# A change to a kernel

A Trainium2 kernel in raw Bass. Each change is traced through the code before it is run; then its result is given, and at the end why.

## The inputs

From the reference program:

~~~python
kernel_name = 'mk_vit_tower_cls_d1_tok_img512_r4_f48026'
~~~

The reference program's inputs, by name, type and shape:

~~~text
x: float32 [8, 512, 64, 2]
cls_tok: float32 [1, 1, 128]
L0_tok_w1: float32 [64, 8]
L0_tok_w2: float32 [64, 8]
L0_tok_w3: float32 [64, 64]
L0_tok_w4: float32 [64, 8]
L0_tok_w5: float32 [64, 8]
L0_tok_w6: float32 [64, 64]
L0_tok_w7: float32 [64, 8]
L0_tok_w8: float32 [64, 8]
L0_tok_w9: float32 [64, 64]
L0_tok_w10: float32 [64, 8]
L0_tok_w11: float32 [64, 8]
L0_tok_w12: float32 [64, 64]
L0_tok_alpha: float32 [1]
L0_tok_gamma: float32 [1]
L0_attn_Wq: float32 [128, 512]
L0_attn_Wk: float32 [128, 512]
L0_attn_rel_content_bias: float32 [1, 8, 1, 64]
L0_ffn_Wr: float32 [128, 8]
L0_ffn_br: float32 [8]
L0_ffn_W1: float32 [8, 128, 512]
L0_ffn_b1: float32 [8, 512]
L0_ffn_W2: float32 [8, 512, 128]
L0_ffn_b2: float32 [8, 128]
~~~

## The kernel

This version passes the check below. Parts that the changes do not touch are left out, as marked.

~~~python
from contextlib import ExitStack
import numpy as np
import concourse.bass as bass
from concourse import mybir
B, L, C = 8, 512, 64
D = 2 * C
DQ = C // 8
ATT = 4
H, DK = 8, 64
DV = D // H
EX, F = 8, 512
P = 128
LT = L // P
FB = F // P
LN_EPS = 1e-5
F32 = mybir.dt.float32
F32R = mybir.dt.float32r
U32 = mybir.dt.uint32
ACT = mybir.ActivationFunctionType
ALU = mybir.AluOpType
AX_X = mybir.AxisListType.X
ROWS = 32
SHIFT = 3 * DQ
VW = C + 2
TOK = B * L + B
TILE = 256
HALF = TILE // P
THR = -(-TOK // TILE)
CAP = (THR + 1) * TILE
DUMMY = EX * CAP
RW = P + 2
NFULL = 2 * TOK // TILE
NT = NFULL + EX
NOWHERE = 1 << 20
STAGES = [max(0, 2 * L * (b + 1) - EX * (TILE - 1) + TILE - 1) // TILE for b in range(B - 1)] + [NFULL]
FW_B1, FW_W2, FW_B2 = F, F + FB, F + FB + F
FW = FW_B2 + D
FBUF, RBUF = 3, 6
C_ID, C_SEL, C_HALF, C_IOTA = 0, P, 3 * P, 4 * P
C_MQ, C_MK, C_ONE, C_NHALF = C_IOTA + EX, C_IOTA + EX + 1, C_IOTA + EX + 2, C_IOTA + EX + 3
C_OWN = C_NHALF + 1
C_ONES = C_OWN + ATT
C_W = C_ONES + P
R_LT, R_DOWN, R_ECAP = C_W, C_W + P, C_W + P + EX
R_THR = R_ECAP + EX
R_TRI = R_THR + THR
R_TILE = R_TRI + EX * EX
R_ID = R_TILE + NFULL
R_NOWHERE = R_ID + 2 * (B * LT + 1)
R_W = R_NOWHERE + HALF
# ... lines 51 to 54 left out
        for part in range(2):
# ... lines 56 to 82 left out
ELEMENT_KINDS = {"exp": LT, "tanh": 4 * LT}
RING = 4
LAG = 4
W_SLOTS = {"k": 1, "q": 1, "v": 1, "max": 1, "shift": 1, "norm": 1, "exp": 1, "tanh": 1, "ft": 1, "fu": 2, "fy": 1}
M_KINDS = ("xT", "tk", "tq", "g", "mix", "yT", "logits", "rank")
def parse(text):
    steps = []
    for w in text.split():
        k = w.rstrip("0123456789") if w != "ln1" else w
        steps.append((k, int(w[len(k):] or 0)))
    return steps
FIRST_HALF = parse("""
# ... lines 95 to 98 left out
TOKENS = parse("""
# ... lines 100 to 103 left out
HEADS = parse("""
    tk tq g0 g1 tanh0 tanh1 tanh2 tanh3 g2 tanh4 tanh5 tanh6 tanh7 g3 tanh8 tanh9 tanh10 tanh11
    g4 tanh12 tanh13 tanh14 tanh15 g5 tanh16 tanh17 tanh18 tanh19 g6 tanh20 tanh21 tanh22 tanh23
    g7 tanh24 tanh25 tanh26 tanh27 tanh28 tanh29 tanh30 tanh31
""")
ROUTE = parse("mix mid lnb yT logits topa topb topc topd rank pos")
SCHED = parse("scha schb schc schd")
CLASS = parse("cls0 clp0 cls1 cls2 clp2 cls3 clp3 cls4 cls5 clp5 cls6")
LENGTH = {"k": 2.5, "q": 2.0, "v": 1.5, "max": 0.8, "neg": 2.5, "shift": 3.5, "qshift": 3.0, "exp": 1.2, "norm": 2.0,
          "ln1": 5.0, "xT": 3.0, "xp": 3.0, "tk": 0.7, "tq": 1.0, "g": 1.0, "tanh": 1.2, "mix": 3.5, "mid": 5.0,
          "lnb": 4.0, "yT": 3.0, "logits": 4.0, "topa": 2.5, "topb": 2.5, "topc": 2.5, "topd": 3.0, "rank": 2.0, "pos": 1.5,
          "scha": 1.5, "schb": 1.5, "schc": 1.5, "schd": 1.5, "cls": 3.0, "clp": 1.0, "ft": 1.0, "fu": 2.5, "fy": 2.5}
LONG = {("v", 1): 3.0, ("max", 15): 2.5, ("exp", 15): 5.0}
def experts(first, end):
    steps = []
    for i in range(first, end + 2):
        steps += [("ft", i)] * (i < end) + [("fu", i - 1)] * (first <= i - 1 < end) + [("fy", i - 2)] * (first <= i - 2)
    return steps
def length(s):
    return LONG.get(s[:2], LENGTH[s[0]])
def weave(*streams):
    timed = []
    for k, (steps, n, start, end) in enumerate(streams):
        total, at = sum(map(length, steps)), 0.0
        for s in steps:
            timed.append((start + (end - start) * at / total, k, (*s, n)))
            at += length(s)
    return [s for _, _, s in sorted(timed, key=lambda x: x[:2])]
def plan():
    steps = [(k, i, 0) for k, i in FIRST_HALF]
    for b in range(B):
        streams = [(HEADS, b, 0.0, 1.0)]
        if b > 0:
            streams.append((ROUTE + SCHED * (b > 1), b - 1, 0.085, 0.62))
# ... lines 138 to 141 left out
        if b == B - 1:
            streams.append((CLASS, B, 0.64, 0.98))
# ... lines 144 to 166 left out
    def use():
        nonlocal full
        u = waiting.pop(0)
        out.extend(full + [("use", u[1], u[2], u[0])])
        full = [("read", u[1], u[2], u[0])] * ((u[1] + 1) % ELEMENT_KINDS[u[0]] == 0)
        if u[0] == "exp":
            out.extend(full)
            full = []
# ... lines 175 to 191 left out
PLAN = plan()
def places():
    w, e, m, nw, ne, nm = {}, {}, {}, 0, 0, 0
    for s in PLAN:
        w[s], e[s], m[s] = nw, ne, nm
        nw += W_SLOTS.get(s[0], 0)
        ne += s[0] in ELEMENT_KINDS
        nm += s[0] in M_KINDS
    return w, e, m
W_AT, E_AT, M_AT = places()
def slot(s, j=0):
    return (W_AT[s] + j) % RING
def eslot(s):
    return E_AT[s] % RING
def tile(t):
    return slice(t * P, (t + 1) * P)
def build(nc, A):
    with ExitStack() as ctx:
        def sb(name, shape, dt=F32):
            return ctx.enter_context(nc.sbuf_tensor(name, shape, dt))
        def sem(name):
            return ctx.enter_context(nc.semaphore(name))
        con = sb("con", [P, R_W])
# ... lines 215 to 219 left out
        biasT = sb("biasT", [DK, H])
        clsr = sb("clsr", [B, D])
        clsx = sb("clsx", [B, D])
        hc = sb("hc", [B, D])
        mh, ml = sb("mh", [P, H, P], F32R), sb("ml", [P, H, P], F32R)
# ... lines 225 to 227 left out
        kc = sb("kc", [DK, H])
        cc = sb("cc", [P, 24])
# ... lines 230 to 238 left out
        ot = sb("ot", [P, ATT, L])
        AT = sb("AT", [P, 2, L])
        h1 = sb("h1", [P, B, LT, D])
        x = sb("x", [P, LT, D])
        xT, yT = sb("xT", [P, 2, L]), sb("yT", [P, L])
        xh, xl = sb("xh", [P, 2, L], F32R), sb("xl", [P, 2, L], F32R)
        vz = sb("vz", [P, 2, LT, H, P], F32R)
        gf = sb("gf", [P, L])
        gh, gl = sb("gh", [P, 2, L], F32R), sb("gl", [P, 2, L], F32R)
        tk, tq = sb("tk", [P, 2, L]), sb("tq", [P, L])
        colc = sb("colc", [P, B])
        sm = sb("sm", [P, 160])
# ... lines 251 to 259 left out
        sd = sb("sd", [1, 1024])
        sched = sb("sched", [1, 2 * NT], U32)
        beyond = sb("beyond", [1, EX], U32)
        zc, oc = sb("zc", [B, 2, D]), sb("oc", [B, D])
# ... lines 264 to 267 left out
        yb = sb("yb", [P, HALF, D])
        ys = sb("ys", [P, 2, HALF, D])
        blank = sb("blank", [P, HALF, RW])
        Xs = nc.dram_tensor("Xs", [DUMMY + TILE, RW], F32).ap()
        fwd = nc.dram_tensor("fwd", [EX, P, FW], F32).ap()
        Z = nc.dram_tensor("Z", [2 * TOK, D], F32).ap()
        W = ctx.enter_context(nc.psum_tensor("W", [P, RING, L], F32))
        AC = ctx.enter_context(nc.psum_tensor("AC", [P, 2, L], F32))
        M = ctx.enter_context(nc.psum_tensor("M", [P, L], F32))
        Y = ctx.enter_context(nc.psum_tensor("Y", [P, L], F32))
        ident = con[:, C_ID:C_ID + P]
        ones = con[:, C_ONES:C_ONES + P]
        zb = vz[:].bitcast(F32).rearrange("p a t h c -> p (a t h c)").rearrange("p (b t s d) -> p b t s d", b=B, t=LT, s=2)
        wqT, wkT = (ot[0:DK, 2 * k:2 * k + 2, :].rearrange("p a (h d) -> p (a h) d", d=P) for k in range(2))
        m32 = (h1[:, 0, :, :], h1[:, 1, :, :])
        FIRST = ((con[:, 0:C_W], A["consts"][:, 0:C_W]), (wqk[:], A["wqk"]), (wv[:], A["wv"]))
        SMALL = ((wqT, A["wqT"]), (wkT, A["wkT"]), (wr[:], A["wr"]), (brb[:], A["brb"]), (ag[:], A["ag"]),
                 (biasT[:], A["biasT"]), (clsr[:], A["cls"]), (yT[:], A["wk"]), (con[:, C_W:R_W], A["consts"][:, C_W:R_W]))
        first_in, consts_in, xin_ready = sem("first_in"), sem("consts_in"), sem("xin_ready")
        pool_set, blank_ready, blank_done = sem("pool_set"), sem("blank_ready"), sem("blank_done")
        setup_pe, setup_dve, setup_act, setup_pool = sem("setup_pe"), sem("setup_dve"), sem("setup_act"), sem("setup_pool")
        w_ready = sem("w_ready")
        w_read = [sem(f"w_read{i}") for i in range(RING)]
        m_ready, m_read = sem("m_ready"), sem("m_read")
# ... lines 292 to 297 left out
        x_ready, vz_hi, vz_ready, xp_ready = sem("x_ready"), sem("vz_hi"), sem("vz_ready"), sem("xp_ready")
        g_ready, ck_ready, col_ready = sem("g_ready"), sem("ck_ready"), sem("col_ready")
# ... lines 300 to 308 left out
        ys_ready, out_done = sem("ys_ready"), [sem(f"out_done{k}") for k in range(RING)]
        z_in = [sem(f"z_in{b}") for b in range(B + 1)]
        sum_ready = sem("sum_ready")
        chain = sem("chain")
        def wait(eng, s, k):
            if k > 0:
                eng.wait_ge(s, k)
        def wait_full(eng, s, j=0):
            wait(eng, w_ready, W_AT[s] + j + 1)
        def wait_read(eng, s, j=0, before=0):
            wait(eng, w_read[slot(s, j)], (W_AT[s] + j) // RING + 1 - before)
        def wait_e(eng, sm_, s, before=0):
            wait(eng, sm_, E_AT[s] + 1 - before)
        def wait_m(eng, s):
            wait(eng, m_ready, M_AT[s] + 1)
        def wait_m_read(eng, s, before=0):
            wait(eng, m_read, M_AT[s] + 1 - before)
        XC, BK, TCC, CCX, T1, LOGIT = 0, 1, 2, 3, 4, 5
        VAR, RSTD, MV, BN = 8, 9, 10, 12
        S_BN, S_MV, S_VE, S_RS = (0, 64), (24, 88), (32, 96), (36, 100)
        S_DEN, S_ST, S_SX, S_SB, S_R = 40, 48, 50, 52, 104
        nhalf = con[:, C_NHALF:C_NHALF + 1]
        urep, rrep, grep = tq[:, 0:P], tk[:, 0, 0:P], tk[:, 0, P:2 * P]
        block = ctx.enter_context(nc.Block())
        @block.sync
        def _(sp):
# ... lines 335 to 347 left out
            def tile_rows(i):
                k = i % RBUF
                if i >= RBUF:
                    sp.wait_ge(sc_done[k], 16 * HALF * (i // RBUF))
                row = sp.value_load(sched[0:1, NT + i:NT + i + 1], min_val=0, max_val=DUMMY)
                sp.dma_start(fr[:, k, :, :], Xs[bass.ds(row, TILE), :].rearrange("(h p) c -> p h c", p=P)
                             ).then_inc(fr_in[k], 16)
            def tile_weights(i):
                k = i % FBUF
                if i >= FBUF:
                    wait_read(sp, ("fy", i - FBUF, B))
                if i < NFULL:
                    ex = sp.value_load(sched[0:1, i:i + 1], min_val=0, max_val=EX - 1)
                    src = fwd[bass.ds(ex, 1), :, :].rearrange("a p c -> p (a c)")
                else:
                    src = fwd[i - NFULL, :, :]
                sp.dma_start(fw[:, k, :], src).then_inc(fw_in[k], 16)
            def blanks():
                for ex in range(EX):
                    row = sp.value_load(beyond[0:1, ex:ex + 1], min_val=0, max_val=DUMMY - TILE)
                    sp.dma_start(Xs[bass.ds(row, TILE), :].rearrange("(h p) c -> p h c", p=P), blank[:]
                                 ).then_inc(blank_done, 16)
                sp.wait_ge(blank_done, 16 * EX)
            for s in PLAN:
# ... lines 372 to 390 left out
                elif kind == "sum":
                    if i == 0:
                        for k in range(RBUF):
                            sp.wait_ge(sc_done[k], 16 * HALF * ((NT - 1 - k) // RBUF + 1))
                    if i < B:
                        src = Z[2 * L * i:2 * L * (i + 1), :].rearrange("(t p s) d -> p t s d", p=P, s=2)
                        sp.dma_start(zb[:, i, :, :, :], src).then_inc(z_in[i], 16)
                    else:
                        sp.dma_start(zc[:], Z[2 * L * B:2 * TOK, :].rearrange("(b s) d -> b s d", s=2)).then_inc(z_in[i], 16)
            for k in range(RING):
                sp.wait_ge(out_done[k], 16 * ((B - k) // RING + 1))
        @block.gpsimd
        def _(pool):
# ... lines 404 to 415 left out
            def rstd(n, k):
                wait(pool, (var1_ready, var2_ready)[k], n + 1)
                g.tensor_tensor(sm[:, S_RS[k]:S_RS[k] + LT], sm[:, S_VE[k]:S_VE[k] + LT], nhalf.to_broadcast([P, LT]),
                                ALU.pow).then_inc((rstd1_ready, rstd2_ready)[k], 1)
# ... lines 420 to 441 left out
            def second_copy(n):
                wait(pool, row_ready, n + 1)
                if n > 0:
                    pool.wait_ge(xs_done[n - 1], 16 * 2 * LT)
                g.tensor_copy(rows[:, 1, :, 0:P], rows[:, 0, :, 0:P])
                for k in range(2):
                    at = R_ID + k * (B * LT + 1) + n * LT
                    ins = g.tensor_copy(rows[:, k, :, P:P + 1].rearrange("p t c -> p (t c)").bitcast(U32), con[:, at:at + LT])
                ins.then_inc(copy_ready, 1)
            def scatter_rows(n):
                wait(pool, copy_ready, n + 1 + (n == B - 1))
                wait(pool, pos_ready, n + 1 + (n == B - 1))
                for k in range(2):
                    for t in range(LT):
                        g.indirect_dma_start(Xs, bass.IndirectOffsetOnAxis(ap=posu[:, k, t:t + 1], axis=0),
                                             rows[:, k, t, :], None).then_inc(xs_done[n], 16)
# ... lines 458 to 502 left out
        def _(act):
            a = nc.scalar
            act.wait_ge(first_in, 16 * len(FIRST))
            def elements(s):
                kind = s[0]
                k, es = slot(s), eslot(s)
                fn, scale = {"exp": (ACT.Exp, float(DQ) ** -0.5), "tanh": (ACT.Tanh, 0.5)}[kind]
                wait_full(act, s)
                wait_e(act, parts_ready, s, RING)
                a.activation(e[:, es, :], W[:, k, :], fn, scale=scale)
                wait_e(act, parts_used, s, RING)
                a.activation(eh[:, es, :], W[:, k, :], fn, scale=scale).then_inc(w_read[k], 1)
            for s in PLAN:
                kind, i, n = s[:3]
# ... lines 517 to 540 left out
                elif kind == "q":
                    wait_full(act, s)
                    wait_read(act, ("k", 0, n))
                    a.copy(trnd[:], W[:, slot(s), :]).then_inc(rounded, 1)
                elif kind == "shift":
                    wait_full(act, s)
                    a.copy(trnd[:], W[:, slot(s), :]).then_inc(rounded, 1)
                elif kind == "xT":
                    wait_m(act, s)
                    wait(act, col_ready, n - 1)
                    a.activation(xT[:, n % 2, :], M[:], ACT.Identity, accum_out=sm[:, S_SX + n % 2:S_SX + n % 2 + 1]
                                 ).then_inc(m_read, 1)
                elif kind == "tk":
                    wait_m(act, s)
                    a.activation(tk[:, n % 2, :], M[:], ACT.Tanh, scale=0.5, bias=cc[:, BK:BK + 1]).then_inc(m_read, 1)
                elif kind == "tq":
                    wait_m(act, s)
                    wait(act, col_ready, n)
                    a.activation(tq[:], M[:], ACT.Tanh, scale=0.5).then_inc(m_read, 1)
                elif kind == "g":
                    wait_m(act, s)
                    wait(act, g_ready, n * H + i)
                    a.activation(gf[:], M[:], ACT.Identity, bias=u[:, i:i + 1]).then_inc(m_read, 1)
                elif kind == "yT":
                    wait_m(act, s)
                    a.copy(yT[:], M[:]).then_inc(m_read, 1)
                elif kind == "logits":
                    wait(act, logits_ready, n + 1)
                    a.activation(pr[:, 0, :, :], rt[:, 0, :, :], ACT.Exp).then_inc(ex_ready, 1)
                elif kind == "fu":
                    if i >= 2:
# ... lines 572 to 580 left out
                elif kind == "sum":
                    act.wait_ge(sum_ready, i + 1)
                    if i < B:
                        dst = A["out"][i, 1:L + 1, :].rearrange("(t p) d -> p t d", p=P)
                        act.dma_start(dst, e[:, i % RING, :].rearrange("p (t d) -> p t d", d=D)).then_inc(out_done[i % RING], 16)
                    else:
                        act.dma_start(A["out"][:, 0, :], oc[:]).then_inc(out_done[i % RING], 16)
        @block.vector
        def _(dve):
            v = nc.vector
            links = [0]
            def link(ins):
                links[0] += 1
                ins.then_inc(chain, 1)
                dve.wait_ge(chain, links[0])
            def moments(src, tiles, r, bn, mv, ve, signal):
                for t in range(tiles):
                    ins = v.bn_stats(bn[0:r, 6 * t:6 * t + 6], src(t))
                link(ins)
                for t in range(tiles):
                    ins = v.bn_aggr(mv[0:r, 2 * t:2 * t + 2], bn[0:r, 6 * t:6 * t + 6])
                link(ins)
                v.tensor_scalar(ve[0:r, 0:tiles], mv[0:r, 1:2 * tiles:2], LN_EPS, None, ALU.add).then_inc(signal, 1)
            def normalise(src, dst, tiles, r, mv, rs):
                for t in range(tiles):
                    ins = v.tensor_scalar(dst(t), src(t), mv[0:r, 2 * t:2 * t + 1], rs[0:r, t:t + 1],
                                          ALU.subtract, ALU.mult)
                return ins
            def less_maximum(r, T, signal):
                r0_, mxs = rt[0:r, 0, 0:T, :], sm[0:r, S_R:S_R + T]
                link(v.tensor_reduce(mxs, r0_, AX_X, ALU.max))
                v.tensor_tensor(r0_, r0_, mxs.unsqueeze(2).to_broadcast([r, T, EX]), ALU.subtract
                                ).then_inc(signal, 1)
            def shares(r, T):
                p1, den = pr[0:r, 0, 0:T, :], sm[0:r, S_R:S_R + T]
                link(v.tensor_reduce(den, p1, AX_X, ALU.add))
                link(v.reciprocal(den, den))
                link(v.tensor_tensor(p1, p1, den.unsqueeze(2).to_broadcast([r, T, EX]), ALU.mult))
            def best(r, T, k, weight):
                p, r1_, den = pr[0:r, k, 0:T, :], rt[0:r, 1, 0:T, :], sm[0:r, S_R:S_R + T]
                down = con[0:r, R_DOWN:R_DOWN + EX].unsqueeze(1).to_broadcast([r, T, EX])
                if k == 1:
                    link(v.scalar_tensor_tensor(p, one[0:r, 0, 0:T, :], -2.0, pr[0:r, 0, 0:T, :], ALU.mult, ALU.add))
                link(v.tensor_reduce(weight, p, AX_X, ALU.max))
                link(v.tensor_tensor(r1_, p, weight.unsqueeze(2).to_broadcast([r, T, EX]), ALU.is_equal))
                link(v.tensor_tensor(r1_, r1_, down, ALU.mult))
                link(v.tensor_reduce(den, r1_, AX_X, ALU.max))
                link(v.tensor_tensor(one[0:r, k, 0:T, :], down, den.unsqueeze(2).to_broadcast([r, T, EX]), ALU.is_equal))
            def either(r, T):
                return v.tensor_tensor(am[0:r, 0:T, :], one[0:r, 0, 0:T, :], one[0:r, 1, 0:T, :], ALU.add)
            def positions(r, T):
                r4 = rt[0:r, 0:2, 0:T, :]
                pos = sm[0:r, S_R:S_R + 2 * T].rearrange("p (k t) -> p k t", k=2)
                for k in range(2):
                    ins = v.tensor_tensor(rt[0:r, k, 0:T, :], one[0:r, k, 0:T, :], rk[0:r, 0:T, :], ALU.mult)
                link(ins)
                link(v.tensor_reduce(pos, r4, AX_X, ALU.add))
                v.tensor_copy(posu[0:r, :, 0:T], pos).then_inc(pos_ready, 1)
            def ecap(r, T):
                return con[0:r, R_ECAP:R_ECAP + EX].unsqueeze(1).to_broadcast([r, T, EX])
            dve.wait_ge(first_in, 16 * len(FIRST))
            dve.wait_ge(pool_set, 1)
            def setup(k):
                if k == 0:
# ... lines 645 to 647 left out
                    for k in range(2):
                        v.tensor_scalar(m32[k], AC[:, k, :].rearrange("p (h d) -> p h d", h=4), float(DK) ** -0.5, None,
                                        ALU.mult)
# ... lines 651 to 653 left out
                    normalise(lambda t: clsr[:], lambda t: clsx[:], 1, B, cc[:, MV:MV + 2], cc[:, RSTD:RSTD + 1]
                              ).then_inc(setup_dve, 1)
                elif k == 1:
                    v.tensor_copy(mh[:, 0:4, :], m32[0])
                    link(v.tensor_copy(mh[:, 4:8, :], m32[1]))
                    v.tensor_tensor(ml[:, 0:4, :], m32[0], mh[:, 0:4, :], ALU.subtract)
                    v.tensor_tensor(ml[:, 4:8, :], m32[1], mh[:, 4:8, :], ALU.subtract).then_inc(setup_dve, 1)
                    dve.wait_ge(setup_pe, 3)
                    v.tensor_copy(cc[:, XC:XC + 1], M[:, 0:1]).then_inc(setup_dve, 1)
                elif k == 2:
                    dve.wait_ge(setup_pe, 4)
                    v.tensor_copy(kc[:], M[0:DK, 0:H]).then_inc(setup_dve, 1)
                elif k == 3:
# ... lines 667 to 669 left out
                    v.tensor_tensor(grep.rearrange("p (h d) -> p h d", h=H),
                                    M[:, H:2 * H].unsqueeze(2).to_broadcast([P, H, DV]),
                                    u[:].unsqueeze(2).to_broadcast([P, H, DV]), ALU.add).then_inc(setup_dve, 1)
# ... lines 673 to 719 left out
            def schedule(part, b):
                first, end = STAGES[b - 1], STAGES[b]
                N = end - first
# ... lines 723 to 758 left out
            def split(s):
                es = eslot(s)
                wait_read(dve, s)
                wait_e(dve, parts_used, s, RING)
                v.tensor_tensor(el[:, es, :], e[:, es, :], eh[:, es, :], ALU.subtract).then_inc(parts_ready, 1)
            for s in PLAN:
# ... lines 765 to 829 left out
                elif kind == "xp":
                    wait_m_read(dve, ("xT", 0, n))
                    link(v.tensor_copy(xh[:, n % 2, :], xT[:, n % 2, :]))
                    v.tensor_tensor(xl[:, n % 2, :], xT[:, n % 2, :], xh[:, n % 2, :], ALU.subtract).then_inc(xp_ready, 1)
                    sx, sb_ = (sm[:, k + n % 2:k + n % 2 + 1] for k in (S_SX, S_SB))
                    link(v.tensor_tensor(sb_, sx, cc[:, XC:XC + 1], ALU.add))
                elif kind == "tk":
                    wait_m_read(dve, s)
                    v.tensor_scalar(tk[:, n % 2, :], tk[:, n % 2, :], cc[:, XC:XC + 1], sm[:, S_SB + n % 2:S_SB + n % 2 + 1], ALU.mult, ALU.add
                                    ).then_inc(ck_ready, 1)
                elif kind == "tq":
                    wait_m_read(dve, s)
                    links[0] += 1
                    v.tensor_tensor_reduce(out=tq[:], in0=tq[:], in1=xT[:, n % 2, :], scale=1.0, scalar=0.0, op0=ALU.mult,
                                           op1=ALU.add, accum_out=sm[:, S_ST:S_ST + 1]).then_inc(chain, 1)
                    dve.wait_ge(chain, links[0])
                    v.tensor_scalar(colc[:, n:n + 1], sm[:, S_ST:S_ST + 1], sm[:, S_SX + n % 2:S_SX + n % 2 + 1], None, ALU.add
                                    ).then_inc(col_ready, 1)
                    if n == B - 1:
                        dve.wait_ge(col_ready, B)
                elif kind == "g":
                    wait_m_read(dve, s)
                    if i >= 2:
                        wait_full(dve, ("tanh", (i - 1) * LT - 1, n))
                    link(v.tensor_copy(gh[:, i % 2, :], gf[:]))
                    v.tensor_tensor(gl[:, i % 2, :], gf[:], gh[:, i % 2, :], ALU.subtract).then_inc(g_ready, 1)
                elif kind == "mid":
                    wait_m(dve, ("mix", 0, n))
                    hf = h1[:, n, :, :].rearrange("p t d -> p (t d)")
                    v.tensor_tensor(hf, M[:], hf, ALU.add).then_inc(m_read, 1)
                    wait_m_read(dve, ("mix", 0, n))
                    moments(lambda t: h1[:, n, t, :], LT, P, sm[:, S_BN[1]:], sm[:, S_MV[1]:], sm[:, S_VE[1]:],
                            var2_ready)
# ... lines 863 to 906 left out
                elif kind == "fy":
                    wait_full(dve, s)
                    if i >= 2:
                        dve.wait_ge(sc_done[(i - 2) % RBUF], 16 * HALF * ((i - 2) // RBUF + 1))
                    wait(dve, ys_ready, i)
                    b2 = fw[:, i % FBUF, FW_B2:FW_B2 + D].unsqueeze(1).to_broadcast([P, HALF, D])
                    v.tensor_tensor(yb[:], W[:, slot(s), 0:TILE].rearrange("p (h d) -> p h d", h=HALF), b2, ALU.add
                                    ).then_inc(w_read[slot(s)], 1)
                    wait_read(dve, s)
                    cw = fr[:, i % RBUF, :, P + 1:P + 2].to_broadcast([P, HALF, D])
                    v.tensor_tensor(ys[:, i % 2, :, :], yb[:], cw, ALU.mult).then_inc(ys_ready, 1)
                elif kind == "sum":
                    dve.wait_ge(z_in[i], 16)
                    if i < B:
                        o = e[:, i % RING, :].rearrange("p (t d) -> p t d", d=D)
                        z, h = zb[:, i, :, :, :], h1[:, i, :, :]
                    else:
                        o, z, h = oc[:].unsqueeze(1), zc[:].unsqueeze(1), hc[:].unsqueeze(1)
                    if RING <= i < B:
                        dve.wait_ge(out_done[i % RING], 16)
                    link(v.tensor_tensor(o, z[:, :, 0, :], z[:, :, 1, :], ALU.add))
                    v.tensor_tensor(o, o, h, ALU.add).then_inc(sum_ready, 1)
        @block.tensor
        def _(pe):
            mm, tr = nc.tensor.matmul, nc.tensor.transpose
            def setup(k):
                if k == 0:
                    pe.wait_ge(consts_in, 16 * len(SMALL))
                    for h in range(H):
                        ins = mm(AC[:, h // 4, (h % 4) * P:(h % 4 + 1) * P], wqT[:, h, :], wkT[:, h, :],
                                 start=True, stop=True)
                    ins.then_inc(setup_pe, 1)
                    for h in range(H):
                        ins = mm(M[:, h:h + 1], wkT[:, h, :], biasT[:, h:h + 1], start=True, stop=True)
                    ins.then_inc(setup_pe, 1)
                elif k == 1:
                    pe.wait_ge(setup_dve, 1)
                    mm(M[:, 0:1], clsx[0:1, :], ident[0:1, 0:1], start=True, stop=True).then_inc(setup_pe, 1)
                elif k == 2:
                    pe.wait_ge(setup_dve, 3)
                    for h in range(H):
                        ins = mm(M[0:DK, h:h + 1], yT[:, h * DK:(h + 1) * DK], cc[:, XC:XC + 1], start=True, stop=True)
                    ins.then_inc(setup_pe, 1)
                elif k == 3:
                    pe.wait_ge(setup_dve, 4)
                    for h in range(H):
                        mm(M[:, h:h + 1], wqT[:, h, :], kc[:, h:h + 1], start=True, stop=True)
                    for h in range(H):
                        ins = mm(M[:, H + h:H + h + 1], m32[h // 4][:, h % 4, :], cc[:, XC:XC + 1], start=True, stop=True)
                    ins.then_inc(setup_pe, 1)
                elif k == 4:
                    pe.wait_ge(setup_dve, 5)
                    mm(M[:, 0:1], urep, cc[:, XC:XC + 1], start=True, stop=True)
                    mm(M[:, 1:2], grep, cc[:, XC:XC + 1], start=True, stop=True).then_inc(setup_pe, 1)
                else:
                    pe.wait_ge(setup_dve, 6)
# ... lines 963 to 976 left out
            def three(out, a, b, start, stop):
                mm(out, a[0], b[0], start=start, stop=False)
                mm(out, a[0], b[1], start=False, stop=False)
                return mm(out, a[1], b[0], start=False, stop=stop)
            def use(s):
# ... lines 982 to 991 left out
                else:
                    head, t = divmod(i, LT)
                    first, last = head % 4 == 0 and t == 0, head % 4 == 3 and t == LT - 1
                    if first:
                        wait(pe, t_read[head // 4], n)
                        wait(pe, vz_ready, n + 1)
                    values = vz[:, n % 2, t, head, :]
# ... lines 999 to 1001 left out
            for s in PLAN:
# ... lines 1003 to 1050 left out
                elif kind == "xT":
                    wait(pe, x_ready, n + 1)
                    for t in range(LT):
                        ins = tr(M[:, tile(t)], x[:, t, :], ident)
                    ins.then_inc(m_ready, 1)
                elif kind == "tk":
                    wait(pe, xp_ready, n + 1)
                    three(M[:], (rreph[:], rrepl[:]), xa, True, True).then_inc(m_ready, 1)
                elif kind == "tq":
                    three(M[:], (greph[:], grepl[:]), xa, True, True).then_inc(m_ready, 1)
                elif kind == "g":
                    three(M[:], (mh[:, i, :], ml[:, i, :]), xa, True, True).then_inc(m_ready, 1)
                elif kind == "tanh":
                    h, t = divmod(i, LT)
                    wait(pe, g_ready, n * H + h + 1)
                    three(w, (xa[0][:, tile(t)], xa[1][:, tile(t)]), (gh[:, h % 2, :], gl[:, h % 2, :]), True, True
                          ).then_inc(w_ready, 1)
                elif kind == "mix":
                    for k in range(2):
                        wait(pe, t_read[k], n + 1)
                    wait(pe, ck_ready, n + 1)
                    for t in range(LT):
                        mm(M[:, tile(t)], AT[:, 0, tile(t)], con[:, C_SEL:C_SEL + P], start=True, stop=False)
# ... lines 1074 to 1115 left out
def kernel(**inputs):
# ... lines 1117 to 1120 left out
    def tok(k):
        return i[f"L0_tok_w{k}"]
# ... lines 1123 to 1129 left out
    xT = i["x"].transpose(0, 3, 2, 1).reshape(B, D, L)
    Wq, Wk = i["L0_attn_Wq"], i["L0_attn_Wk"]
    W1, W2, b1, b2 = i["L0_ffn_W1"], i["L0_ffn_W2"], i["L0_ffn_b1"], i["L0_ffn_b2"]
# ... lines 1133 to 1153 left out
    A = {k: nc.dram_tensor(f"in_{k}", a.shape, F32, kind="ExternalInput").ap() for k, a in arrays.items()}
    A["out"] = nc.dram_tensor("out_0", (B, L + 1, D), F32, kind="ExternalOutput").ap()
# ... lines 1156 to 1159 left out
~~~

## The check

Each version is built for the chip and then run in the instruction-level simulator with its race detector on. The run must end, and the outputs must be finite and agree with the reference within bounds. A version can fail by a data race, a semaphore race, a deadlock, NaN or inf, wrong values, a read of memory that it has not written, or a refusal by the build. The simulator fills memory that was never written with NaN and refuses most reads of bytes that still belong to an earlier tile.

## Change 1, to the kernel above

~~~diff
--- before.py
+++ after.py
@@ -84,7 +84,7 @@
 RING = 4
 LAG = 4
 W_SLOTS = {"k": 1, "q": 1, "v": 1, "max": 1, "shift": 1, "norm": 1, "exp": 1, "tanh": 1, "ft": 1, "fu": 2, "fy": 1}
-M_KINDS = ("xT", "tk", "tq", "g", "mix", "yT", "logits", "rank")
+M_KINDS = ("xT", "tk", "tq", "qp", "kp", "mix", "yT", "logits", "rank")
 def parse(text):
     steps = []
     for w in text.split():
@@ -101,16 +101,13 @@
     exp0 exp1 exp2 exp3 exp4 exp5 exp6 exp7 exp8 exp9 exp10 exp11 exp12 exp13 exp14 exp15
     norm0 norm1 norm2 norm3 ln1 xT xp
 """)
-HEADS = parse("""
-    tk tq g0 g1 tanh0 tanh1 tanh2 tanh3 g2 tanh4 tanh5 tanh6 tanh7 g3 tanh8 tanh9 tanh10 tanh11
-    g4 tanh12 tanh13 tanh14 tanh15 g5 tanh16 tanh17 tanh18 tanh19 g6 tanh20 tanh21 tanh22 tanh23
-    g7 tanh24 tanh25 tanh26 tanh27 tanh28 tanh29 tanh30 tanh31
-""")
+HEADS = parse("tk tq qp0 kp0 qp1 kp1 " + " ".join(
+    " ".join(f"tanh{8 * j + i}" for i in range(8)) + (f" qp{j + 2} kp{j + 2} " if j < 2 else " ") for j in range(4)))
 ROUTE = parse("mix mid lnb yT logits topa topb topc topd rank pos")
 SCHED = parse("scha schb schc schd")
 CLASS = parse("cls0 clp0 cls1 cls2 clp2 cls3 clp3 cls4 cls5 clp5 cls6")
 LENGTH = {"k": 2.5, "q": 2.0, "v": 1.5, "max": 0.8, "neg": 2.5, "shift": 3.5, "qshift": 3.0, "exp": 1.2, "norm": 2.0,
-          "ln1": 5.0, "xT": 3.0, "xp": 3.0, "tk": 0.7, "tq": 1.0, "g": 1.0, "tanh": 1.2, "mix": 3.5, "mid": 5.0,
+          "ln1": 5.0, "xT": 3.0, "xp": 3.0, "tk": 0.7, "tq": 1.0, "qp": 1.0, "kp": 1.0, "tanh": 1.2, "mix": 3.5, "mid": 5.0,
           "lnb": 4.0, "yT": 3.0, "logits": 4.0, "topa": 2.5, "topb": 2.5, "topc": 2.5, "topd": 3.0, "rank": 2.0, "pos": 1.5,
           "scha": 1.5, "schb": 1.5, "schc": 1.5, "schd": 1.5, "cls": 3.0, "clp": 1.0, "ft": 1.0, "fu": 2.5, "fy": 2.5}
 LONG = {("v", 1): 3.0, ("max", 15): 2.5, ("exp", 15): 5.0}
@@ -120,6 +117,8 @@
         steps += [("ft", i)] * (i < end) + [("fu", i - 1)] * (first <= i - 1 < end) + [("fy", i - 2)] * (first <= i - 2)
     return steps
 def length(s):
+    if s[0] == "tanh":
+        return 2 * LENGTH["tanh"] * (s[1] % 2)
     return LONG.get(s[:2], LENGTH[s[0]])
 def weave(*streams):
     timed = []
@@ -219,13 +218,15 @@
         ag = sb("ag", [P, 2])
         biasT = sb("biasT", [DK, H])
         clsr = sb("clsr", [B, D])
-        clsx = sb("clsx", [B, D])
         hc = sb("hc", [B, D])
-        mh, ml = sb("mh", [P, H, P], F32R), sb("ml", [P, H, P], F32R)
+        clsx = hc
+        wqh, wql = sb("wqh", [P, H * DK], F32R), sb("wql", [P, H * DK], F32R)
+        wkh, wkl = sb("wkh", [P, H * DK], F32R), sb("wkl", [P, H * DK], F32R)
+        bias2 = sb("bias2", [P, H // 2])
         u = sb("u", [P, H])
         rreph, rrepl = sb("rreph", [P, P], F32R), sb("rrepl", [P, P], F32R)
         greph, grepl = sb("greph", [P, P], F32R), sb("grepl", [P, P], F32R)
-        kc = sb("kc", [DK, H])
+        kc, qc = sb("kc", [DK, H]), sb("qc", [DK, H])
         cc = sb("cc", [P, 24])
         xin = sb("xin", [P, L])
         trnd = sb("trnd", [P, L], F32R)
@@ -240,11 +241,12 @@
         AT = sb("AT", [P, 2, L])
         h1 = sb("h1", [P, B, LT, D])
         x = sb("x", [P, LT, D])
-        xT, yT = sb("xT", [P, 2, L]), sb("yT", [P, L])
+        xT, yT = sb("xT", [P, L]), sb("yT", [P, L])
         xh, xl = sb("xh", [P, 2, L], F32R), sb("xl", [P, 2, L], F32R)
         vz = sb("vz", [P, 2, LT, H, P], F32R)
         gf = sb("gf", [P, L])
-        gh, gl = sb("gh", [P, 2, L], F32R), sb("gl", [P, 2, L], F32R)
+        qh, ql = sb("qh", [P, 2, L], F32R), sb("ql", [P, 2, L], F32R)
+        kh, kl = sb("kh", [P, 2, L], F32R), sb("kl", [P, 2, L], F32R)
         tk, tq = sb("tk", [P, 2, L]), sb("tq", [P, L])
         colc = sb("colc", [P, B])
         sm = sb("sm", [P, 160])
@@ -257,15 +259,13 @@
         rk = sb("rk", [P, LT, EX])
         rt = sb("rt", [P, 3, LT, EX])
         posu = sb("posu", [P, 2, LT], U32)
-        sd = sb("sd", [1, 1024])
+        sd = sb("sd", [1, 5 * EX + NFULL * (EX + 3)])
         sched = sb("sched", [1, 2 * NT], U32)
         beyond = sb("beyond", [1, EX], U32)
-        zc, oc = sb("zc", [B, 2, D]), sb("oc", [B, D])
         fw = sb("fw", [P, FBUF, FW])
         fr = sb("fr", [P, RBUF, HALF, RW])
         fx = sb("fx", [P, 2, TILE])
         hs = sb("hs", [P, 2, FB, TILE])
-        yb = sb("yb", [P, HALF, D])
         ys = sb("ys", [P, 2, HALF, D])
         blank = sb("blank", [P, HALF, RW])
         Xs = nc.dram_tensor("Xs", [DUMMY + TILE, RW], F32).ap()
@@ -275,14 +275,16 @@
         AC = ctx.enter_context(nc.psum_tensor("AC", [P, 2, L], F32))
         M = ctx.enter_context(nc.psum_tensor("M", [P, L], F32))
         Y = ctx.enter_context(nc.psum_tensor("Y", [P, L], F32))
+        zc, oc = ot[0:B, 0, 0:2 * D].rearrange("p (s d) -> p s d", s=2), AT[0:B, 0, 0:D]
         ident = con[:, C_ID:C_ID + P]
         ones = con[:, C_ONES:C_ONES + P]
         zb = vz[:].bitcast(F32).rearrange("p a t h c -> p (a t h c)").rearrange("p (b t s d) -> p b t s d", b=B, t=LT, s=2)
         wqT, wkT = (ot[0:DK, 2 * k:2 * k + 2, :].rearrange("p a (h d) -> p (a h) d", d=P) for k in range(2))
-        m32 = (h1[:, 0, :, :], h1[:, 1, :, :])
+        wq32 = h1[:, 0, :, :].rearrange("p t d -> p (t d)")
         FIRST = ((con[:, 0:C_W], A["consts"][:, 0:C_W]), (wqk[:], A["wqk"]), (wv[:], A["wv"]))
         SMALL = ((wqT, A["wqT"]), (wkT, A["wkT"]), (wr[:], A["wr"]), (brb[:], A["brb"]), (ag[:], A["ag"]),
-                 (biasT[:], A["biasT"]), (clsr[:], A["cls"]), (yT[:], A["wk"]), (con[:, C_W:R_W], A["consts"][:, C_W:R_W]))
+                 (biasT[:], A["biasT"]),
+                 (bias2[0:DK, :], A["biasT"][:, 0:H:2]), (bias2[DK:P, :], A["biasT"][:, 1:H:2]), (clsr[:], A["cls"]), (yT[:], A["wk"]), (con[:, C_W:R_W], A["consts"][:, C_W:R_W]))
         first_in, consts_in, xin_ready = sem("first_in"), sem("consts_in"), sem("xin_ready")
         pool_set, blank_ready, blank_done = sem("pool_set"), sem("blank_ready"), sem("blank_done")
         setup_pe, setup_dve, setup_act, setup_pool = sem("setup_pe"), sem("setup_dve"), sem("setup_act"), sem("setup_pool")
@@ -296,7 +298,7 @@
         rounded, shift_rows, shift_ready, v1_hi = sem("rounded"), sem("shift_rows"), sem("shift_ready"), sem("v1_hi")
         var1_ready, rstd1_ready, var2_ready, rstd2_ready = sem("var1"), sem("rstd1"), sem("var2"), sem("rstd2")
         x_ready, vz_hi, vz_ready, xp_ready = sem("x_ready"), sem("vz_hi"), sem("vz_ready"), sem("xp_ready")
-        g_ready, ck_ready, col_ready = sem("g_ready"), sem("ck_ready"), sem("col_ready")
+        qk_ready, ck_ready, col_ready = sem("g_ready"), sem("ck_ready"), sem("col_ready")
         row_ready, copy_ready = sem("row_ready"), sem("copy_ready")
         logits_ready, ex_ready = sem("logits_ready"), sem("ex_ready")
         route_ready, pos_ready = sem("route_ready"), sem("pos_ready")
@@ -396,7 +398,7 @@
                         src = Z[2 * L * i:2 * L * (i + 1), :].rearrange("(t p s) d -> p t s d", p=P, s=2)
                         sp.dma_start(zb[:, i, :, :, :], src).then_inc(z_in[i], 16)
                     else:
-                        sp.dma_start(zc[:], Z[2 * L * B:2 * TOK, :].rearrange("(b s) d -> b s d", s=2)).then_inc(z_in[i], 16)
+                        sp.dma_start(zc, Z[2 * L * B:2 * TOK, :].rearrange("(b s) d -> b s d", s=2)).then_inc(z_in[i], 16)
             for k in range(RING):
                 sp.wait_ge(out_done[k], 16 * ((B - k) // RING + 1))
         @block.gpsimd
@@ -506,7 +508,7 @@
             def elements(s):
                 kind = s[0]
                 k, es = slot(s), eslot(s)
-                fn, scale = {"exp": (ACT.Exp, float(DQ) ** -0.5), "tanh": (ACT.Tanh, 0.5)}[kind]
+                fn, scale = {"exp": (ACT.Exp, float(DQ) ** -0.5), "tanh": (ACT.Tanh, 0.5 * float(DK) ** -0.5)}[kind]
                 wait_full(act, s)
                 wait_e(act, parts_ready, s, RING)
                 a.activation(e[:, es, :], W[:, k, :], fn, scale=scale)
@@ -547,8 +549,8 @@
                     a.copy(trnd[:], W[:, slot(s), :]).then_inc(rounded, 1)
                 elif kind == "xT":
                     wait_m(act, s)
-                    wait(act, col_ready, n - 1)
-                    a.activation(xT[:, n % 2, :], M[:], ACT.Identity, accum_out=sm[:, S_SX + n % 2:S_SX + n % 2 + 1]
+                    wait(act, col_ready, n)
+                    a.activation(xT[:], M[:], ACT.Identity, accum_out=sm[:, S_SX + n % 2:S_SX + n % 2 + 1]
                                  ).then_inc(m_read, 1)
                 elif kind == "tk":
                     wait_m(act, s)
@@ -557,10 +559,14 @@
                     wait_m(act, s)
                     wait(act, col_ready, n)
                     a.activation(tq[:], M[:], ACT.Tanh, scale=0.5).then_inc(m_read, 1)
-                elif kind == "g":
+                elif kind == "qp":
                     wait_m(act, s)
-                    wait(act, g_ready, n * H + i)
-                    a.activation(gf[:], M[:], ACT.Identity, bias=u[:, i:i + 1]).then_inc(m_read, 1)
+                    wait(act, qk_ready, n * H + 2 * i)
+                    a.activation(gf[:], M[:], ACT.Identity, bias=bias2[:, i:i + 1]).then_inc(m_read, 1)
+                elif kind == "kp":
+                    wait_m(act, s)
+                    wait(act, qk_ready, n * H + 2 * i + 1)
+                    a.copy(gf[:], M[:]).then_inc(m_read, 1)
                 elif kind == "yT":
                     wait_m(act, s)
                     a.copy(yT[:], M[:]).then_inc(m_read, 1)
@@ -584,7 +590,7 @@
                         dst = A["out"][i, 1:L + 1, :].rearrange("(t p) d -> p t d", p=P)
                         act.dma_start(dst, e[:, i % RING, :].rearrange("p (t d) -> p t d", d=D)).then_inc(out_done[i % RING], 16)
                     else:
-                        act.dma_start(A["out"][:, 0, :], oc[:]).then_inc(out_done[i % RING], 16)
+                        act.dma_start(A["out"][:, 0, :], oc).then_inc(out_done[i % RING], 16)
         @block.vector
         def _(dve):
             v = nc.vector
@@ -645,31 +651,31 @@
                     dve.wait_ge(consts_in, 16 * len(SMALL))
                     moments(lambda t: clsr[:], 1, B, cc[:, BN:BN + 6], cc[:, MV:MV + 2], cc[:, VAR:VAR + 1], setup_pool)
                     dve.wait_ge(setup_pe, 2)
-                    for k in range(2):
-                        v.tensor_scalar(m32[k], AC[:, k, :].rearrange("p (h d) -> p h d", h=4), float(DK) ** -0.5, None,
-                                        ALU.mult)
+                    v.tensor_copy(wq32, AC[:, 0, :])
+                    v.tensor_scalar(bias2[:], bias2[:], float(DK) ** 0.5, None, ALU.mult)
                     link(v.tensor_copy(u[:], M[:, 0:H]))
                     v.tensor_copy(urep.rearrange("p (h d) -> p h d", h=H), u[:].unsqueeze(2).to_broadcast([P, H, DV]))
                     dve.wait_ge(cls_pool, 1)
                     normalise(lambda t: clsr[:], lambda t: clsx[:], 1, B, cc[:, MV:MV + 2], cc[:, RSTD:RSTD + 1]
                               ).then_inc(setup_dve, 1)
                 elif k == 1:
-                    v.tensor_copy(mh[:, 0:4, :], m32[0])
-                    link(v.tensor_copy(mh[:, 4:8, :], m32[1]))
-                    v.tensor_tensor(ml[:, 0:4, :], m32[0], mh[:, 0:4, :], ALU.subtract)
-                    v.tensor_tensor(ml[:, 4:8, :], m32[1], mh[:, 4:8, :], ALU.subtract).then_inc(setup_dve, 1)
+                    v.tensor_copy(wkh[:], yT[:])
+                    link(v.tensor_copy(wqh[:], wq32))
+                    v.tensor_tensor(wkl[:], yT[:], wkh[:], ALU.subtract)
+                    v.tensor_tensor(wql[:], wq32, wqh[:], ALU.subtract).then_inc(setup_dve, 1)
                     dve.wait_ge(setup_pe, 3)
                     v.tensor_copy(cc[:, XC:XC + 1], M[:, 0:1]).then_inc(setup_dve, 1)
                 elif k == 2:
                     dve.wait_ge(setup_pe, 4)
-                    v.tensor_copy(kc[:], M[0:DK, 0:H]).then_inc(setup_dve, 1)
+                    v.tensor_copy(kc[:], M[0:DK, 0:H])
+                    v.scalar_tensor_tensor(qc[:], M[0:DK, H:2 * H], float(DK) ** -0.5, biasT[:], ALU.mult, ALU.add
+                                           ).then_inc(setup_dve, 1)
                 elif k == 3:
                     dve.wait_ge(setup_pe, 5)
                     v.tensor_scalar(rrep.rearrange("p (h d) -> p h d", h=H),
                                     M[:, 0:H].unsqueeze(2).to_broadcast([P, H, DV]), float(DK) ** -0.5, None, ALU.mult)
-                    v.tensor_tensor(grep.rearrange("p (h d) -> p h d", h=H),
-                                    M[:, H:2 * H].unsqueeze(2).to_broadcast([P, H, DV]),
-                                    u[:].unsqueeze(2).to_broadcast([P, H, DV]), ALU.add).then_inc(setup_dve, 1)
+                    v.tensor_copy(grep.rearrange("p (h d) -> p h d", h=H),
+                                  M[:, H:2 * H].unsqueeze(2).to_broadcast([P, H, DV])).then_inc(setup_dve, 1)
                 elif k == 4:
                     dve.wait_ge(setup_pe, 6)
                     v.tensor_copy(rreph[:], rrep)
@@ -829,8 +835,8 @@
                               ).then_inc(x_ready, 1)
                 elif kind == "xp":
                     wait_m_read(dve, ("xT", 0, n))
-                    link(v.tensor_copy(xh[:, n % 2, :], xT[:, n % 2, :]))
-                    v.tensor_tensor(xl[:, n % 2, :], xT[:, n % 2, :], xh[:, n % 2, :], ALU.subtract).then_inc(xp_ready, 1)
+                    link(v.tensor_copy(xh[:, n % 2, :], xT[:]))
+                    v.tensor_tensor(xl[:, n % 2, :], xT[:], xh[:, n % 2, :], ALU.subtract).then_inc(xp_ready, 1)
                     sx, sb_ = (sm[:, k + n % 2:k + n % 2 + 1] for k in (S_SX, S_SB))
                     link(v.tensor_tensor(sb_, sx, cc[:, XC:XC + 1], ALU.add))
                 elif kind == "tk":
@@ -840,19 +846,20 @@
                 elif kind == "tq":
                     wait_m_read(dve, s)
                     links[0] += 1
-                    v.tensor_tensor_reduce(out=tq[:], in0=tq[:], in1=xT[:, n % 2, :], scale=1.0, scalar=0.0, op0=ALU.mult,
+                    v.tensor_tensor_reduce(out=tq[:], in0=tq[:], in1=xT[:], scale=1.0, scalar=0.0, op0=ALU.mult,
                                            op1=ALU.add, accum_out=sm[:, S_ST:S_ST + 1]).then_inc(chain, 1)
                     dve.wait_ge(chain, links[0])
                     v.tensor_scalar(colc[:, n:n + 1], sm[:, S_ST:S_ST + 1], sm[:, S_SX + n % 2:S_SX + n % 2 + 1], None, ALU.add
                                     ).then_inc(col_ready, 1)
                     if n == B - 1:
                         dve.wait_ge(col_ready, B)
-                elif kind == "g":
+                elif kind in ("qp", "kp"):
+                    hi, lo = (qh, ql) if kind == "qp" else (kh, kl)
                     wait_m_read(dve, s)
                     if i >= 2:
-                        wait_full(dve, ("tanh", (i - 1) * LT - 1, n))
-                    link(v.tensor_copy(gh[:, i % 2, :], gf[:]))
-                    v.tensor_tensor(gl[:, i % 2, :], gf[:], gh[:, i % 2, :], ALU.subtract).then_inc(g_ready, 1)
+                        wait_full(dve, ("tanh", 8 * (i - 1) - 1, n))
+                    link(v.tensor_copy(hi[:, i % 2, :], gf[:]))
+                    v.tensor_tensor(lo[:, i % 2, :], gf[:], hi[:, i % 2, :], ALU.subtract).then_inc(qk_ready, 1)
                 elif kind == "mid":
                     wait_m(dve, ("mix", 0, n))
                     hf = h1[:, n, :, :].rearrange("p t d -> p (t d)")
@@ -910,18 +917,18 @@
                         dve.wait_ge(sc_done[(i - 2) % RBUF], 16 * HALF * ((i - 2) // RBUF + 1))
                     wait(dve, ys_ready, i)
                     b2 = fw[:, i % FBUF, FW_B2:FW_B2 + D].unsqueeze(1).to_broadcast([P, HALF, D])
-                    v.tensor_tensor(yb[:], W[:, slot(s), 0:TILE].rearrange("p (h d) -> p h d", h=HALF), b2, ALU.add
+                    v.tensor_tensor(ys[:, i % 2, :, :], W[:, slot(s), 0:TILE].rearrange("p (h d) -> p h d", h=HALF), b2, ALU.add
                                     ).then_inc(w_read[slot(s)], 1)
                     wait_read(dve, s)
                     cw = fr[:, i % RBUF, :, P + 1:P + 2].to_broadcast([P, HALF, D])
-                    v.tensor_tensor(ys[:, i % 2, :, :], yb[:], cw, ALU.mult).then_inc(ys_ready, 1)
+                    v.tensor_tensor(ys[:, i % 2, :, :], ys[:, i % 2, :, :], cw, ALU.mult).then_inc(ys_ready, 1)
                 elif kind == "sum":
                     dve.wait_ge(z_in[i], 16)
                     if i < B:
                         o = e[:, i % RING, :].rearrange("p (t d) -> p t d", d=D)
                         z, h = zb[:, i, :, :, :], h1[:, i, :, :]
                     else:
-                        o, z, h = oc[:].unsqueeze(1), zc[:].unsqueeze(1), hc[:].unsqueeze(1)
+                        o, z, h = oc.unsqueeze(1), zc.unsqueeze(1), hc[:].unsqueeze(1)
                     if RING <= i < B:
                         dve.wait_ge(out_done[i % RING], 16)
                     link(v.tensor_tensor(o, z[:, :, 0, :], z[:, :, 1, :], ALU.add))
@@ -933,8 +940,7 @@
                 if k == 0:
                     pe.wait_ge(consts_in, 16 * len(SMALL))
                     for h in range(H):
-                        ins = mm(AC[:, h // 4, (h % 4) * P:(h % 4 + 1) * P], wqT[:, h, :], wkT[:, h, :],
-                                 start=True, stop=True)
+                        ins = tr(AC[:, 0, h * DK:(h + 1) * DK], wqT[:, h, :], ident[0:DK, 0:DK])
                     ins.then_inc(setup_pe, 1)
                     for h in range(H):
                         ins = mm(M[:, h:h + 1], wkT[:, h, :], biasT[:, h:h + 1], start=True, stop=True)
@@ -945,14 +951,16 @@
                 elif k == 2:
                     pe.wait_ge(setup_dve, 3)
                     for h in range(H):
-                        ins = mm(M[0:DK, h:h + 1], yT[:, h * DK:(h + 1) * DK], cc[:, XC:XC + 1], start=True, stop=True)
+                        head = slice(h * DK, (h + 1) * DK)
+                        mm(M[0:DK, h:h + 1], yT[:, head], cc[:, XC:XC + 1], start=True, stop=True)
+                        ins = mm(M[0:DK, H + h:H + h + 1], wq32[:, head], cc[:, XC:XC + 1], start=True, stop=True)
                     ins.then_inc(setup_pe, 1)
                 elif k == 3:
                     pe.wait_ge(setup_dve, 4)
                     for h in range(H):
                         mm(M[:, h:h + 1], wqT[:, h, :], kc[:, h:h + 1], start=True, stop=True)
                     for h in range(H):
-                        ins = mm(M[:, H + h:H + h + 1], m32[h // 4][:, h % 4, :], cc[:, XC:XC + 1], start=True, stop=True)
+                        ins = mm(M[:, H + h:H + h + 1], wkT[:, h, :], qc[:, h:h + 1], start=True, stop=True)
                     ins.then_inc(setup_pe, 1)
                 elif k == 4:
                     pe.wait_ge(setup_dve, 5)
@@ -990,8 +998,8 @@
                     g = t * ATT + at
                     ins = three(Y[0:C + 1, :], (v1h[:, g, 0:C + 1], v1l[:, g, 0:C + 1]), (h, l_), t == 0, t == LT - 1)
                 else:
-                    head, t = divmod(i, LT)
-                    first, last = head % 4 == 0 and t == 0, head % 4 == 3 and t == LT - 1
+                    head, t = i // 8 * 2 + i % 2, i % 8 // 2
+                    first, last = i % (4 * LT) == 0, (i + 1) % (4 * LT) == 0
                     if first:
                         wait(pe, t_read[head // 4], n)
                         wait(pe, vz_ready, n + 1)
@@ -1058,13 +1066,21 @@
                     three(M[:], (rreph[:], rrepl[:]), xa, True, True).then_inc(m_ready, 1)
                 elif kind == "tq":
                     three(M[:], (greph[:], grepl[:]), xa, True, True).then_inc(m_ready, 1)
-                elif kind == "g":
-                    three(M[:], (mh[:, i, :], ml[:, i, :]), xa, True, True).then_inc(m_ready, 1)
-                elif kind == "tanh":
-                    h, t = divmod(i, LT)
-                    wait(pe, g_ready, n * H + h + 1)
-                    three(w, (xa[0][:, tile(t)], xa[1][:, tile(t)]), (gh[:, h % 2, :], gl[:, h % 2, :]), True, True
-                          ).then_inc(w_ready, 1)
+                elif kind == "qp":
+                    three(M[:], (wqh[:, tile(i)], wql[:, tile(i)]), xa, True, True).then_inc(m_ready, 1)
+                elif kind == "kp":
+                    three(M[:], (wkh[:, tile(i)], wkl[:, tile(i)]), xa, True, True).then_inc(m_ready, 1)
+                elif kind == "tanh" and i % 2 == 0:
+                    j, t = i // 8, i % 8 // 2
+                    wait(pe, qk_ready, n * H + 2 * (j + 1))
+                    wait_read(pe, ("tanh", i + 1, n), before=1)
+                    for part, (kp, qp) in enumerate(((kh, qh), (kh, ql), (kl, qh))):
+                        for r in range(2):
+                            head = slice(r * DK, (r + 1) * DK)
+                            ins = mm(W[:, slot(("tanh", i + r, n)), :], kp[head, j % 2, tile(t)], qp[head, j % 2, :],
+                                     start=part == 0, stop=part == 2)
+                            if part == 2:
+                                ins.then_inc(w_ready, 1)
                 elif kind == "mix":
                     for k in range(2):
                         wait(pe, t_read[k], n + 1)
~~~

### Trace

1. Hunks in order.
 - `M_KINDS`: `g` becomes `qp`, `kp`.
 - `HEADS`: four qp/kp pairs; even tanh steps get length 0, odd ones 2.4.
 - SBUF: `clsx = hc`; `mh/ml` become `wqh/wql/wkh/wkl`; `bias2` and `qc` are added; `xT` becomes single; `gh/gl` become `qh/ql/kh/kl`; `sd` shrinks; `zc`, `oc` become views of `ot`, `AT`; `yb` goes.
 - `wq32` replaces `m32`; `SMALL` gets two DMAs.
 - `g_ready` becomes `qk_ready`.
 - ACT: tanh scale, `xT` wait, qp/kp evacuation.
 - DVE: setup 0 to 3, xp, tq, qp/kp, fy, sum.
 - PE: setup 0, 2, 3, head order in `use`, projections, paired tanh.

2. Algebra. Formerly each head gave x·(scale·Wk Wqᵀx + u), with u = Wk·bias. Now W holds k·(q + 8·bias), because `bias2` is multiplied by `float(DK) ** 0.5` = 8, and tanh is scaled by 0.5/8. That is 0.5·(k·q/8 + k·bias), the same value. For the class token, `qc` = q/8 + `biasT`, and `wkT[:, h, :]` times `qc` gives scale·Wk q + u, the old `grep`. `rrep` keeps its 1/8. The values agree.

3. Setup shapes. `tr(AC[:, 0, h*64:...], wqT[:, h, :], ident[0:64, 0:64])` takes [64,128] to [128,64]; eight fill 512 columns, one bank, all fp32. `wq32` is 4×128 = 512 wide. Setup 2 writes M columns 0-7 and 8-15 on 64 partitions; each is a lone start/stop matmul, so cleared bits harm no sum. `setup_pe` still goes 2, 3, 4, 5, 6 and `setup_dve` 1, 3, 4, 5, 6. `scalar_tensor_tensor` has one PSUM input and one SBUF input, both from partition 0: legal.

4. Does setup 0 read `ident` before it lands? It comes in `FIRST`, and the printed branch waits on `consts_in` only. The PE's opening lines and the place of setup in the plan are left out. The k and q steps need `wqk`, also in `FIRST`, so a wait on `first_in` is needed by that code too; no printed line shows it broken.

5. `wkT` is now read in setup 3, not only in setup 0. It shares `ot` with `wqT`, which setup 3 already read, and DVE setup 3 waits `setup_pe` 5. The writers of `ot` in batch 0 are left out; nothing printed places slots 2 and 3 earlier than slots 0 and 1. `yT` is read by DVE setup 1 and PE setup 2; ACT rewrites it only at a `yT` step after `m_ready`.

6. DVE dependencies. The `wq32` copy and in-place `bias2` are followed by `link(v.tensor_copy(u...))`, a wait on a later instruction of the strict FIFO. `wkh` and `wqh` precede the link, then the differences are taken. ACT reads `bias2` only after `m_ready` of qp0, downstream of `xp_ready`, which DVE signals later. Its DMAs are covered by `16 * len(SMALL)` = 176.

7. The `bias2` DMAs read every second element of DRAM. The Trainium skill's DMA page says a non-contiguous last dimension lowers to one descriptor per element: 64×4 = 256 tiny runs per DMA, far under 65,535 per engine. That is slow, not illegal there. Whether the builder objects is not shown; it stays a residual risk.

8. Plan adjacency. For tanh i even, `at` does not advance, so i+1 has the same time and the same stream k; a stable sort on (time, k) leaves them neighbours. So no step with W slots falls between, and W_AT differs by 1: two different banks of the four. A `use` step could be inserted, but it has no W slot.

9. Paired matmuls. i=0: j=0, t=0, head rows 0-63 to slot a and 64-127 to slot b; i=30: j=3, t=3. Do concurrent row tiles share a bank? The Trainium skill's PSUM page makes two row tiles in one bank a collision; here r picks the bank, and all three parts of one r use the same row tile. So no. `start=part == 0` opens each bank once; both `w_ready` increments come in step order i, i+1, and matmuls complete in program order. lhsT [64,128], rhs [64,512] start at the same partition.

10. Does taking both slots early deadlock? `wait_read(pe, ("tanh", i + 1, n), before=1)` asks for the occupant four positions earlier, which lies before tanh i in the plan. If that is element E-3 (E being tanh i's element), ACT's read needs `parts_used` through E-7. With `LAG = 4` that use is issued well before tanh i; the uses routine is partly left out. The odd step matches no printed PE branch, and its tile is already produced. No cycle.

11. `use`: i=0..15 gives heads 0-3, i=16..31 heads 4-7; i=15 is head 3, t=3; i=16 is head 4, t=0. first at 0 and 16, last at 15 and 31. The read after `(u[1] + 1) % 16 == 0` matches. e holds keys by queries for that head and t, and `vz[:, n % 2, t, head, :]` follows. Good.

12. qk ring. ACT qp i waits n·8+2i and kp i n·8+2i+1, so `gf` was read. PE waits n·8+2(j+1): j=2 needs n·8+6, reached by kp2, planned after tanh7. DVE overwriting slot 0 at i=2 waits for tanh 7, at i=3 for tanh 15: last readers of j=0 and 1. For i=0 of the next batch, the `split` of tanh 31 waits on its read, which follows its matmuls. Closed.

13. Single `xT`: does ACT overwrite it while DVE reads? `wait(act, col_ready, n)` needs tq of n-1, whose reduction is the last printed reader of `xT`, after xp. tq opens `HEADS` of n-1, before xT of n near the end of `TOKENS`. No race or cycle.

14. fy in place: the first write of `ys[:, i % 2]` now precedes the multiply, but the `sc_done[(i - 2) % RBUF]` wait stands above it, and `wait_read(dve, s)` orders the second instruction.

15. `zc` in `ot`: SP waits all `sc_done` first, which descends from batch 7's ln1 through its rows. `oc` in `AT`: mix of batch 7 finished before mid and routing, again before the final scatters. `clsx = hc`: PE reads it in setup 1; the hc writer in class_tokens is left out.

16. Space: +8192 for q/k, +48 for `bias2` and `qc`; -2048 `xT`, -2528 `sd` (1024 to 392 floats), -1536 `zc/oc`, -512 `clsx`, -1024 `yb`: +592 bytes. The total cannot be formed, but growth is small. Uses of `sd` are in lines left out.

17. Weighing: no printed line breaks. The riskiest new access is the paired row-tile matmul into two W slots, closed by `wait_read(pe, ("tanh", i + 1, n), before=1)` and the separate banks. Residual risks are the strided DMA, `sd` bounds and the hc alias. The forecast is a pass.

Verdict before the run: it passes the check (chance of passing: 75 in 100).

### Result

The version was refused by the build.

~~~text
ValueError: Your last dimension for in_biasT ap.ap=[[2, 256]] isn't contiguous! This results in O(n) DMAs for 1 element each. Fix or silence with `dma_start(..., allow_slow_non_contiguous=True)` or `with nc.allow_non_contiguous_dma(reason=...)`, which add [1, 1] padding
  line 1172, in kernel: build(nc, A)
  line 335, in build: @block.sync
  line 341, in _: sp.dma_start(dst, src).then_inc(consts_in, 16)
~~~

## Trying a fix

Step 7 found this. In `in_biasT`, the `[[2, 256]]` is one `bias2` entry of `SMALL`: step 2 from `0:H:2`, 64×4 elements; `1:H:2` repeats the slip. A repair can use a contiguous source; `kernel` can lay one out without more SBUF.

~~~diff
--- before.py
+++ after.py
@@ -285,5 +285,5 @@
         SMALL = ((wqT, A["wqT"]), (wkT, A["wkT"]), (wr[:], A["wr"]), (brb[:], A["brb"]), (ag[:], A["ag"]),
                  (biasT[:], A["biasT"]),
-                 (bias2[0:DK, :], A["biasT"][:, 0:H:2]), (bias2[DK:P, :], A["biasT"][:, 1:H:2]), (clsr[:], A["cls"]), (yT[:], A["wk"]), (con[:, C_W:R_W], A["consts"][:, C_W:R_W]))
+                 (bias2[:], A["bias2"]), (clsr[:], A["cls"]), (yT[:], A["wk"]), (con[:, C_W:R_W], A["consts"][:, C_W:R_W]))
         first_in, consts_in, xin_ready = sem("first_in"), sem("consts_in"), sem("xin_ready")
         pool_set, blank_ready, blank_done = sem("pool_set"), sem("blank_ready"), sem("blank_done")
@@ -1168,4 +1168,5 @@
     arrays = {k: np.ascontiguousarray(a) for k, a in arrays.items()}
     nc = _bacc.Bacc("TRN2", target_bir_lowering=False, num_devices=1)
+    arrays["bias2"] = np.concatenate([arrays["biasT"][:, 0::2], arrays["biasT"][:, 1::2]], axis=0)
     A = {k: nc.dram_tensor(f"in_{k}", a.shape, F32, kind="ExternalInput").ap() for k, a in arrays.items()}
     A["out"] = nc.dram_tensor("out_0", (B, L + 1, D), F32, kind="ExternalOutput").ap()
~~~

The new input is [128, 4], even heads above odd ones, so one contiguous DMA fills `bias2` with the same values. `SMALL` falls to ten entries, and its waits follow `len(SMALL)`. SBUF does not grow. The left-out input feeding likely walks `arrays`, so it should carry the new key. The refusal may still hide a fault in the paired matmuls or the `hc` alias; neither has run yet. A pass is likelier than not. Chance of passing: 77 in 100.

The patched version deadlocked.

~~~text
DeadlockException: Deadlock detected!
simulate(): machine quiescent with 18 timeline(s) still parked — deadlock:
  Core 0: PE waits for ACT, ACT waits for PE.
  Core 0: PE is stuck at I-9526 (Matmult, kernel.py:986): m_read (Sem116) is 17 and must be >= 18. ACT I-2669 (TensorCo
~~~

### A second try, on top of the first

The refusal is gone; a second fault, hidden by it, shows. The message is cut, but `m_read` 17 fits this count: batch 0's M steps take numbers 0 to 10, then `xT`, `tk`, `tq`, `qp0`, `kp0`, `qp1` of batch 1 take 11 to 16. `HEADS` is 48.1 long, so `kp1` falls at 4.7/48.1 = 0.098, between `mix` at 0.085 and `mid` at 0.141. `mix` is 17, `kp1` 18. PE's `kp1` needs `mid`'s read of M; DVE, in plan order, first waits for ACT's `kp1` copy, which waits for PE. Formerly `g1` was at 0.056 and `g2` at 0.177. A repair keeps M steps out from between `mix` and `mid`; starting `ROUTE` later leaves the heads' order alone.

~~~diff
--- before.py
+++ after.py
@@ -134,5 +134,5 @@
         streams = [(HEADS, b, 0.0, 1.0)]
         if b > 0:
-            streams.append((ROUTE + SCHED * (b > 1), b - 1, 0.085, 0.62))
+            streams.append((ROUTE + SCHED * (b > 1), b - 1, 0.1, 0.62))
         if b + 1 < B:
             streams.append((TOKENS, b + 1, 0.0, 0.97))
~~~

`mix` now follows `kp1` (0.098) and still precedes `tanh0` (0.119); `mid` falls at 0.154, or 0.146 with `SCHED`, well before `qp2` at 0.318. That breaks the cycle in every batch. Later route steps shift by at most 0.015, and the end stays 0.62. Risks are hidden plan rules sensitive to that shift, and races or the `hc` alias in code that no run has reached. A pass is likelier than not. Chance of passing: 73 in 100.

The patched version passed the check.

The run confirms both edits together: the entry loads and the plan completes; the patched version was not run on a chip. It cures both faults and keeps the whole change, giving up only the earlier start of `ROUTE`, whose `mix` now stands behind `kp1`. A contiguous source was one repair, not the only one: the refusal also offers a flag that allows the slow access. That the input feeding walks `arrays` was a guess at left-out lines. PE's wait for the previous read of `M` is in left-out lines too, but the deadlock message shows it. The margin, 0.098 against 0.1, hangs on `LENGTH`.

## Why change 1 failed

Two rules decide the case. The first comes from the build: in raw Bass, a `dma_start` whose last dimension is not contiguous is refused unless it is explicitly allowed. The Trainium skill's DMA page gives the reason, one descriptor per element, and advises a contiguous last dimension. Before the change the bias was loaded whole, so its source had no column step. The patch sets no permission flag; it lays the even and odd heads out on the host.

The second holds for any buffer with one slot that several engines serve in order: the engine that frees the slot must reach that read without first waiting for anything that depends on the next fill. `M` is such a buffer. The fill is `mix`, and the read that frees it is in `mid`, a separate step. DVE's step for a projection waits for ACT's read of that projection, so no projection may fall between `mix` and `mid`. Before the change the spacing of the `g` steps left that interval free. The new `HEADS` moved a projection into it, while the fixed start of `ROUTE` stayed.

On a chip. The build refuses this version, so no program exists and nothing reaches a chip.

The trace in hindsight. Step 7 found the two strided DMAs but wrote "That is slow, not illegal there" and left the build's own check as a residual risk. It measured the access only against the descriptor limit. The slice `0:H:2` against a row of `H` = 8 showed before the run that no two elements are adjacent, and the cited page asks for a rearrangement in that case.

The second fault was missed. Step 1 noted the new head order, step 10 looked for a cycle in the W slots only, and step 12 called the qk ring "Closed" without placing the projections against `mix` and `mid`. The lengths in `LENGTH` and the start 0.085 were enough to see a projection fall between them.

Step 17 listed the strided DMA as a residual risk and still forecast a pass. Its "no printed line breaks" was false, and it ranked the paired matmul as the riskiest new access. The patched version passed with the paired matmuls, the `hc` alias and the reduced `sd` as the change left them.

To carry over. When a change adds a DMA with a column step on its DRAM side, write out the folded access pattern and check that the last dimension has step 1 or that the access is explicitly allowed; staying under the descriptor limit does not make it acceptable to the build. When a change moves steps in a shared plan, place each new or moved user of a single buffer against every fill whose read is a later step, and ask whether the engine that makes that read waits on the new user first.
